# A change to a kernel

A Trainium2 kernel in Tile. Each change is traced through the code before it is run; then its result is given, and at the end why.

## The kernel

This version passes the check below. Parts that the changes do not touch are left out, as marked.

~~~python
from contextlib import ExitStack
import numpy as np
import concourse.bacc as bacc
import concourse.bass as bass
import concourse.tile as tile
from concourse import mybir
from concourse._compat import with_exitstack
from concourse.bass_utils import run_bass_kernel_spmd
F32 = mybir.dt.float32
AF = mybir.ActivationFunctionType
ALU = mybir.AluOpType
AX = mybir.AxisListType
PSUM = bass.MemoryType.PSUM
DRAM = bass.MemoryType.DRAM
P = 128
LN_EPS = 1e-5
RMS_EPS = 1e-6
L2_EPS2 = 1e-24
MIN_LOG_DECAY = -110.0
KC = 4
Q = 32
NQ = P // Q
GH = 4
PE1 = P + 1
def constant_table():
    i = np.arange(P)
    t, s = i[:, None], i[None, :]
    parts = {
        "identx": t == np.arange(-1, P)[None, :],
        "upto": t <= s,
        "before": t < s,
    }
    where, at = {}, 0
    for name, a in parts.items():
        where[name] = (at, at + a.shape[1])
        at += a.shape[1]
    return np.concatenate([a.astype(np.float32) for a in parts.values()], axis=1), where
@with_exitstack
def adaln_block(
# ... lines 40 to 49 left out
    a_log: bass.AP,
    norm_w: bass.AP,
    w_gate: bass.AP,
    w_up: bass.AP,
    w_down: bass.AP,
    table: bass.AP,
    out: bass.AP,
    where: dict,
):
    nc = tc.nc
    NT, C = x.shape
    CC = C // P
    B = c_t.shape[2]
    T = NT // B
    NCH = T // P
    NTILE = NT // P
    NK = w_heads.shape[0]
    NV = 2 * NK
    NS = 2 * NCH
    NBP = B // 2
    FF = w_gate.shape[1]
    FC = FF // P
    WI = 2 * 640
    assert C == 256 and T == 256 and B % 2 == 0 and NK % GH == 0
    keep = ctx.enter_context(tc.tile_pool(name="keep", bufs=1))
    small = ctx.enter_context(tc.tile_pool(name="small", bufs=4))
    dram = ctx.enter_context(tc.tile_pool(name="dram", bufs=2, space=DRAM))
    ps_in = ctx.enter_context(tc.tile_pool(name="ps_in", bufs=2, space=PSUM))
    ps_inv = ctx.enter_context(tc.tile_pool(name="ps_inv", bufs=3, space=PSUM))
    ps_mix = ctx.enter_context(tc.tile_pool(name="ps_mix", bufs=3, space=PSUM))
    def bank(pool, shape, name):
        return pool.tile(shape, F32, tag=pool.name, name=name)
    consts = keep.tile([P, table.shape[1]], F32, name="consts")
# ... lines 83 to 85 left out
    ident = identx[:, 1:PE1]
    halves = keep.tile([P, 16], F32, name="halves")
    nc.vector.memset(halves, 0.5)
    minus_halves = keep.tile([P, 16], F32, name="minus_halves")
    nc.vector.memset(minus_halves, -0.5)
    def rsqrt(out, in_):
        n = in_.shape[1]
        nc.gpsimd.tensor_tensor(out=out, in0=in_, in1=minus_halves[:, :n], op=ALU.pow)
    x_v = x.rearrange("(n p) c -> p n c", p=P)
    sc_t = keep.tile([P, CC, B], F32, name="sc_t")
    nc.scalar.dma_start(out=sc_t, in_=c_t)
    wmod_v = wmod.rearrange("(k p) (m c) -> p k m c", p=P, m=6)
    conv_sb = keep.tile([P, NK, 4, KC], F32, name="conv_sb")
    nc.scalar.dma_start(out=conv_sb, in_=conv_w)
    norm = keep.tile([P, 1], F32, name="norm")
    nc.scalar.dma_start(out=norm, in_=norm_w)
    nc.scalar.activation(sc_t, sc_t, AF.Silu)
    mod_t = keep.tile([P, 4, CC, B], F32, name="mod_t")
    beta = keep.tile([P, NTILE, NV], F32, name="beta")
    g_in = keep.tile([P, B, NV], F32, name="g_in")
    g_ex = keep.tile([P, B, NV], F32, name="g_ex")
    h_dram = [dram.tile([P, CC, 2 * T], F32, name=f"h_dram{i}", bufs=1) for i in range(NBP)]
    d_dram = dram.tile([NK, B, NCH, 2, PE1], F32, name="d_dram", bufs=1)
    y_dram = [dram.tile([P, 2 * NCH, C], F32, name=f"y_dram{i}", bufs=1) for i in range(NBP)]
    def normed(pool, src, n, tag):
        stats = small.tile([P, n, 6], F32, tag=f"stats{tag}", name=f"stats{tag}")
        mv = small.tile([P, n, 2], F32, tag=f"mv{tag}", name=f"mv{tag}")
        for i in range(n):
            nc.vector.bn_stats(stats[:, i, :], src[:, i, :])
            nc.vector.bn_aggr(mv[:, i, :], stats[:, i, :])
        rstd = small.tile([P, n], F32, tag=f"rstd{tag}", name=f"rstd{tag}")
        nc.vector.tensor_scalar_add(rstd, mv[:, :, 1], LN_EPS)
        rsqrt(rstd, rstd)
        xn = pool.tile([P, n, C], F32, tag=f"xn{tag}", name=f"xn{tag}")
        for i in range(n):
            nc.vector.tensor_scalar(
                xn[:, i, :], src[:, i, :], mv[:, i, 0:1], rstd[:, i : i + 1], ALU.subtract, ALU.mult
            )
        return xn
    def modulated(xn, b, dst, m):
        ps = bank(ps_mix, [P, CC, NCH, P], "ps_h")
        for k in range(CC):
            for i in range(NCH):
                nc.tensor.transpose(ps[:, k, i, :], xn[:, i, k * P : (k + 1) * P], ident)
        for k in range(CC):
            nc.scalar.activation(
                dst[:, k, :],
                ps[:, k].rearrange("p i t -> p (i t)"),
                AF.Identity,
                bias=mod_t[:, m, k, b : b + 1],
                scale=mod_t[:, m + 1, k, b : b + 1],
            )
    with tc.tile_pool(name="start", bufs=2) as start:
        x_sb = start.tile([P, NTILE, C], F32, name="x_sb", bufs=1)
        for b in range(B):
            nc.sync.dma_start(out=x_sb[:, 2 * b : 2 * b + 2, :], in_=x_v[:, 2 * b : 2 * b + 2, :])
        h_t = start.tile([P, CC, NT], F32, name="h_t", bufs=1)
        log_d = start.tile([P, NTILE, NV], F32, name="log_d", bufs=1)
        wmod_ss = start.tile([P, CC, 4, C], F32, name="wmod_ss", bufs=1)
# ... lines 145 to 147 left out
        wba = start.tile([P, CC, 2 * NV], F32, name="wba", bufs=1)
        nc.scalar.dma_start(out=wba, in_=w_ba)
        bias_bc = start.tile([P, NV], F32, name="bias_bc", bufs=1)
        nc.scalar.dma_start(out=bias_bc, in_=dt_bias.partition_broadcast(P))
        rate = start.tile([P, NV], F32, name="rate", bufs=1)
# ... lines 153 to 167 left out
        for b in range(B):
            xn = normed(start, x_sb[:, 2 * b : 2 * b + 2, :], NCH, "a")
            modulated(xn, b, h_t[:, :, b * T : (b + 1) * T], 0)
            if b % 2:
                nc.sync.dma_start(out=h_dram[b // 2], in_=h_t[:, :, (b - 1) * T : (b + 1) * T])
        b_pre = start.tile([P, NTILE, NV], F32, name="b_pre", bufs=1)
        a_pre = start.tile([P, NTILE, NV], F32, name="a_pre", bufs=1)
# ... lines 175 to 196 left out
        y = start.tile([P, NTILE, NV], F32, name="sp_y", bufs=1)
        w = start.tile([P, NTILE, NV], F32, name="sp_w", bufs=1)
        r = start.tile([P, NTILE, NV], F32, name="sp_r", bufs=1)
        nc.scalar.activation(y, a_pre, AF.Abs)
        nc.scalar.activation(y, y, AF.Exp, scale=-1.0)
# ... lines 202 to 217 left out
        ld_odd = start.tile([P, B, NV], F32, name="ld_odd", bufs=1)
        nc.vector.tensor_copy(ld_odd, ld2)
        for mask, dst in (("upto", g_in), ("before", g_ex)):
# ... lines 221 to 230 left out
        dec = start.tile([P, NTILE, NV], F32, name="dec", bufs=1)
        nc.scalar.activation(dec, log_d, AF.Exp)
        nc.vector.memset(dec[0:1], 0.0)
        d_rows = start.tile([NV, NTILE, PE1], F32, name="d_rows", bufs=1)
# ... lines 235 to 244 left out
    with ExitStack() as scope:
        rec_pool = scope.enter_context(tc.tile_pool(name="rec", bufs=6))
        two = scope.enter_context(tc.tile_pool(name="two", bufs=2))
        single = scope.enter_context(tc.tile_pool(name="single", bufs=1))
        mixp = scope.enter_context(tc.tile_pool(name="mixp", bufs=4))
        t_inv = [single.tile([P, 2 * NS, P], F32, name=f"t_inv{i}") for i in range(2)]
        x_even = single.tile([P, 2 * NS, 2 * Q], F32, name="x_even")
        y_odd = single.tile([P, 2 * NS, Q], F32, name="y_odd")
        x_top = single.tile([2 * Q, 2 * NS, 2 * Q], F32, name="x_top")
        w_low = single.tile([P, 2 * NS, P], F32, name="w_low")
        for t in (*t_inv, x_even, y_odd, x_top, w_low):
            nc.gpsimd.memset(t, 0.0)
        def convolved(dst, ps, taps):
            nc.scalar.activation(dst, ps, AF.Copy, scale=taps[:, KC - 1 : KC])
            late = mixp.tile([P, 2, T], F32, tag="late", name="late", bufs=2)
            nc.scalar.activation(
                late[:, :, KC - 1 :], ps[:, :, : T - KC + 1], AF.Copy, scale=taps[:, 0:1]
            )
            for d in range(1, KC - 1):
                nc.vector.scalar_tensor_tensor(
                    out=dst[:, :, d:],
                    in0=ps[:, :, : T - d],
                    scalar=taps[:, KC - 1 - d : KC - d],
                    in1=dst[:, :, d:],
                    op0=ALU.mult,
                    op1=ALU.add,
                )
            nc.gpsimd.tensor_tensor(
                out=dst[:, :, KC - 1 :], in0=dst[:, :, KC - 1 :], in1=late[:, :, KC - 1 :], op=ALU.add
            )
        def projected(w, h_bp, name):
            ps = bank(ps_in, [P, 2, T], name)
            for k in range(CC):
                nc.tensor.matmul(
                    ps.rearrange("p b t -> p (b t)"),
                    lhsT=w[k],
                    rhs=h_bp[:, k, :],
                    start=(k == 0),
                    stop=(k == CC - 1),
                )
            return ps
        def norms2(src, name):
            n2 = small.tile([P, 2, NCH], F32, tag=name, name=name)
# ... lines 288 to 291 left out
            for i in range(2):
                for n in range(NCH):
                    junk = mixp.tile([P, P], F32, tag="junk", name="junk", bufs=2)
# ... lines 295 to 299 left out
        def stage_a(kh, bp, hp, wk, h_bp, scr):
            rec = {"kh": kh, "bp": bp, "hp": hp, "h": h_bp}
            dbc = two.tile([P, 2, NS * PE1], F32, tag="dbc", name="dbc")
            nc.sync.dma_start(
# ... lines 304 to 308 left out
            k_t = rec_pool.tile([P, 2, T], F32, tag="k_t", name="k_t")
# ... lines 310 to 314 left out
            nk = small.tile([P, 2 * NCH], F32, tag="nk", name="nk", bufs=7)
# ... lines 316 to 318 left out
            rk2 = small.tile([P, 2 * NCH], F32, tag="rk2", name="rk2")
            nc.vector.reciprocal(rk2, n2f)
            bk = small.tile([P, 2 * NCH, 2], F32, tag="bk", name="bk")
# ... lines 322 to 327 left out
            diag = single.tile([P, 2 * NS, PE1], F32, tag="diag", name="diag")
# ... lines 329 to 335 left out
            e = rec_pool.tile([P, 2, NS, PE1], F32, tag="e", name="e")
# ... lines 337 to 351 left out
            a_t = rec_pool.tile([P, 2, NS, P], F32, tag="a_t", name="a_t")
# ... lines 353 to 367 left out
        def stage_b(scr, scr_x, scr_y):
            blk = single.tile([P, Q, Q], F32, tag="blk", name="blk")
            nc.sync.dma_start(out=blk, in_=scr)
            xb = single.tile([P, Q, Q], F32, tag="xb", name="xb")
# ... lines 372 to 374 left out
            for j in range(1, Q - 1):
                m = Q - 1 - j
                tmp = single.tile([P, m, j], F32, tag="tmp", name="tmp", bufs=2)
# ... lines 378 to 391 left out
        def prepare(kh, bp, h_bp, wh):
            cv = two.tile([P, 3, 2, T], F32, tag="cv", name="cv")
# ... lines 394 to 398 left out
            gz = two.tile([P, 2, NCH, 2, P], F32, tag="gz", name="gz")
# ... lines 400 to 412 left out
            eps_q = small.tile([P, 2 * NCH], F32, tag="eps_q", name="eps_q")
            nc.vector.tensor_scalar_mul(eps_q, n2.rearrange("p i n -> p (i n)"), RMS_EPS)
            return cv, gz, eps_q
        def levels(rec, scr_x, scr_y, tt):
# ... lines 417 to 419 left out
            for q in range(NQ):
                rows, cols = slice(q * Q, (q + 1) * Q), slice(q * Q, (q + 1) * Q)
                nc.sync.dma_start(out=tt[rows, :, cols], in_=yv[hp, q])
                if q % 2:
                    nc.sync.dma_start(out=y_odd[rows], in_=yv[hp, q])
                else:
                    half = slice(q * Q // 2, q * Q // 2 + Q)
                    nc.sync.dma_start(out=x_even[rows, :, half], in_=xv[hp, q])
                if q < 2:
                    nc.sync.dma_start(out=x_top[rows, :, cols], in_=xv[hp, q])
            a_f = rec["a"].rearrange("p i s t -> p (i s) t")
            NP = 2 * NS
            ps = bank(ps_inv, [P, NP, 2 * Q], "ps_w")
            for s in range(NP):
                nc.tensor.matmul(ps[:, s, :], lhsT=a_f[:, s, :], rhs=x_even[:, s, :], start=True, stop=True)
            nc.vector.tensor_copy(w_low[Q : 2 * Q, :, 0:Q], ps[Q : 2 * Q, :, 0:Q])
            nc.scalar.copy(w_low[3 * Q :, :, 2 * Q : 3 * Q], ps[3 * Q :, :, Q : 2 * Q])
            yield
            ps = bank(ps_inv, [P, NP, Q], "ps_t")
            for s in range(NP):
                nc.tensor.matmul(ps[:, s, :], lhsT=w_low[:, s, :], rhs=y_odd[:, s, :], start=True, stop=True)
            nc.vector.tensor_scalar_mul(tt[0:Q, :, Q : 2 * Q], ps[0:Q], -1.0)
            nc.scalar.activation(tt[2 * Q : 3 * Q, :, 3 * Q :], ps[2 * Q : 3 * Q], AF.Copy, scale=-1.0)
            low = mixp.tile([Q, NP, Q], F32, tag="low", name="low", bufs=1)
# ... lines 444 to 450 left out
            for s in range(NP):
                nc.tensor.matmul(
                    ps[:, s, :], lhsT=a_f[0 : 2 * Q, s, :], rhs=x_top[:, s, :], start=True, stop=True
                )
            w2 = single.tile([P, NP, 2 * Q], F32, tag="w2", name="w2")
            nc.scalar.copy(w2[2 * Q :], ps[2 * Q :])
            yield
            ps = bank(ps_inv, [2 * Q, NP, 2 * Q], "ps_t2")
            for s in range(NP):
                nc.tensor.matmul(
                    ps[:, s, :],
                    lhsT=w2[2 * Q :, s, :],
# ... lines 463 to 468 left out
        def attend(rec, i, cv, gz, eps_q, tt, og_t):
# ... lines 470 to 480 left out
            vn = two.tile([P, NCH, 2, P], F32, tag="vn", name="vn")
# ... lines 482 to 493 left out
            aq = two.tile([P, NCH, 2, P], F32, tag="aq", name="aq")
# ... lines 495 to 500 left out
            cross = two.tile([P, 2, 2, P], F32, tag="cross", name="cross")
# ... lines 502 to 507 left out
            u0 = two.tile([P, 2, P], F32, tag="u", name="u0")
            nc.scalar.copy(u0, ps_u)
            yield
            o = two.tile([P, NCH, 2, P], F32, tag="o", name="o")
# ... lines 512 to 517 left out
            rr = two.tile([P, 2, P], F32, tag="rr", name="rr")
# ... lines 519 to 538 left out
            u1 = two.tile([P, 2, P], F32, tag="u", name="u1")
# ... lines 540 to 545 left out
            ss = small.tile([P, NCH, 2], F32, tag="ss", name="ss")
            for n in range(NCH):
                for h in range(2):
                    junk = mixp.tile([P, P], F32, tag="junk", name="junk", bufs=2)
# ... lines 550 to 560 left out
            rs = small.tile([P, NS], F32, tag="rs", name="rs")
            rsqrt(rs, ss.rearrange("p n h -> p (n h)"))
            gate = gz[:, i]
            nc.gpsimd.tensor_tensor(
                out=gate,
                in0=gate,
                in1=rs.rearrange("p (n h) -> p n h", h=2)[:, :, :, None].to_broadcast([P, NCH, 2, P]),
                op=ALU.mult,
            )
            og = mixp.tile([P, NCH, 2, P], F32, tag="og", name="og", bufs=2)
            nc.vector.tensor_tensor(out=og, in0=o, in1=gate, op=ALU.mult)
# ... lines 572 to 576 left out
            nc.scalar.activation(og_t, ps_g, AF.Copy, scale=norm)
        def shares(ya, first, og_p, wo):
            for i in range(2):
                ps_y = bank(ps_mix, [P, NCH, C], "ps_y")
# ... lines 581 to 596 left out
        def tokens(bp):
            if bp not in h_now:
                h_now[bp] = two.tile([P, CC, 2 * T], F32, tag="h_bp", name=f"h_bp{bp}")
                nc.sync.dma_start(out=h_now[bp], in_=h_dram[bp])
            return h_now[bp]
        groups = [(bp, k0) for bp in range(NBP) for k0 in range(0, NK, GH)]
        def ahead(g, recs, scratch):
            bp, k0 = groups[g]
            scr = dram.tile([P, Q, Q], F32, tag="scr", name="scr")
            scr_x = dram.tile([P, Q, Q], F32, tag="scr_x", name="scr_x")
            scr_y = dram.tile([P, Q, Q], F32, tag="scr_y", name="scr_y")
            scratch[:] = scr_x, scr_y
            h_bp = tokens(bp)
            wk = two.tile([P, GH, CC, P], F32, tag="wk", name="wk")
            nc.scalar.dma_start(out=wk, in_=w_keys[k0 // GH])
            for hp in range(GH):
                for rec in stage_a(k0 + hp, bp, hp, wk, h_bp, scr):
                    if not recs or recs[-1] is not rec:
                        recs.append(rec)
                    yield 3.0
            for _ in stage_b(scr, scr_x, scr_y):
                yield 1.0
        def all_of(gen):
            for _ in gen:
                pass
# ... lines 622 to 624 left out
        ya = og_p = wo = None
        waiting = iter(())
        for g, (bp, k0) in enumerate(groups):
            if k0 == 0:
                ya = two.tile([P, 2 * NCH, C], F32, tag="ya", name="ya")
# ... lines 630 to 632 left out
            for hp in range(GH):
                rec = recs[hp]
                wh = two.tile([P, WI], F32, tag="wh", name="wh")
# ... lines 636 to 639 left out
                if hp % 2 == 0:
                    turns.append(waiting)
                    og_p = two.tile([P, 2, 2, NCH, 2, P], F32, tag="og_p", name="og_p", bufs=1)
                    wo = two.tile([P, 2, 2, C], F32, tag="wo", name="wo", bufs=1)
# ... lines 644 to 648 left out
                    )
                    waiting = shares(ya, k0 + hp == 0, og_p, wo)
                second = [attend(rec, i, *shared, tt, og_p[:, hp % 2, i]) for i in range(2)]
                while turns or second:
# ... lines 653 to 661 left out
            all_of(background)
            if k0 + GH == NK:
                all_of(waiting)
                nc.sync.dma_start(out=y_dram[bp], in_=ya)
            recs, scratch = next_recs, next_scratch
    wpool = ctx.enter_context(tc.tile_pool(name="weights", bufs=1))
    wmod_gates = wpool.tile([P, CC, 2, C], F32, name="wmod_gates")
    for k in range(CC):
        nc.scalar.dma_start(out=wmod_gates[:, k], in_=wmod_v[:, k, 2:6:3, :])
    wg = wpool.tile([P, CC, FF], F32, name="wg")
    nc.sync.dma_start(out=wg, in_=w_gate.rearrange("(k p) f -> p k f", p=P))
    wu = wpool.tile([P, CC, FF], F32, name="wu")
    nc.scalar.dma_start(out=wu, in_=w_up.rearrange("(k p) f -> p k f", p=P))
    wd = wpool.tile([P, FC, C], F32, name="wd")
    nc.sync.dma_start(out=wd, in_=w_down.rearrange("(k p) c -> p k c", p=P))
    fp = ctx.enter_context(tc.tile_pool(name="ffn", bufs=2))
    out_v = out.rearrange("(n p) c -> p n c", p=P)
    for b in range(B):
        sc_b = fp.tile([P, CC, P], F32, tag="sc_b", name="sc_b")
        nc.vector.tensor_copy(sc_b, sc_t[:, :, b : b + 1].to_broadcast([P, CC, P]))
        ps = bank(ps_mix, [P, 2, C], "ps_gate")
        for k in range(CC):
            nc.tensor.matmul(
                ps.rearrange("p m c -> p (m c)"),
                lhsT=sc_b[:, k, :],
                rhs=wmod_gates[:, k].rearrange("p m c -> p (m c)"),
                start=(k == 0),
                stop=(k == CC - 1),
            )
        gab = fp.tile([P, 2, C], F32, tag="gab", name="gab")
        sgn = fp.tile([P, 2, C], F32, tag="sgn", name="sgn")
        nc.scalar.activation(gab, ps, AF.Abs)
        nc.vector.tensor_scalar_max(gab, gab, 0.25)
        nc.vector.tensor_scalar(sgn, ps, 0.0, 2.0, ALU.is_ge, ALU.mult)
        nc.vector.scalar_tensor_tensor(
            out=gab, in0=sgn, scalar=-1.0, in1=gab, op0=ALU.add, op1=ALU.mult
        )
        y_b = fp.tile([P, NCH, C], F32, tag="y_b", name="y_b")
        nc.sync.dma_start(out=y_b, in_=y_dram[b // 2][:, b % 2 * NCH : (b % 2 + 1) * NCH, :])
        x_b = fp.tile([P, NCH, C], F32, tag="x_b", name="x_b")
        nc.scalar.dma_start(out=x_b, in_=x_v[:, 2 * b : 2 * b + 2, :])
        x1 = fp.tile([P, NCH, C], F32, tag="x1", name="x1")
        nc.vector.tensor_tensor(
            out=x1, in0=y_b, in1=gab[:, 0:1, :].to_broadcast([P, NCH, C]), op=ALU.mult
        )
        nc.vector.tensor_tensor(out=x1, in0=x1, in1=x_b, op=ALU.add)
        xn = normed(fp, x1, NCH, "b")
        h2 = fp.tile([P, CC, T], F32, tag="h2", name="h2")
        modulated(xn, b, h2, 2)
        for n in range(NCH):
            hid = fp.tile([P, FF], F32, tag="hid", name="hid")
            for f0 in range(0, FF, 512):
                pair = []
                for wt, pool in ((wg, ps_in), (wu, ps_inv)):
                    ps = bank(pool, [P, 512], "ps_ff")
                    for k in range(CC):
                        nc.tensor.matmul(
                            ps,
                            lhsT=h2[:, k, n * P : (n + 1) * P],
                            rhs=wt[:, k, f0 : f0 + 512],
                            start=(k == 0),
                            stop=(k == CC - 1),
                        )
                    pair.append(ps)
                nc.scalar.activation(hid[:, f0 : f0 + 512], pair[0], AF.Silu)
                nc.vector.tensor_tensor(
                    out=hid[:, f0 : f0 + 512], in0=hid[:, f0 : f0 + 512], in1=pair[1], op=ALU.mult
                )
            mag = fp.tile([P, FF // 4, 4], F32, tag="mag", name="mag")
            nc.scalar.activation(mag.rearrange("p g i -> p (g i)"), hid, AF.Abs)
            c1 = fp.tile([P, FF // 4, 3], F32, tag="c1", name="c1")
            c2 = fp.tile([P, FF // 4, 2], F32, tag="c2", name="c2")
            c3 = fp.tile([P, FF // 4, 1], F32, tag="c3", name="c3")
            for lag, cmp in ((1, c1), (2, c2), (3, c3)):
                nc.vector.tensor_tensor(
                    out=cmp, in0=mag[:, :, : 4 - lag], in1=mag[:, :, lag:], op=ALU.is_ge
                )
            d = fp.tile([P, FF // 4, 4], F32, tag="d", name="d")
            nc.vector.tensor_tensor(out=d[:, :, 0:1], in0=c1[:, :, 0:1], in1=c3, op=ALU.add)
            nc.vector.tensor_tensor(
                out=d[:, :, 1:3], in0=c1[:, :, 1:3], in1=c1[:, :, 0:2], op=ALU.subtract
            )
            nc.vector.scalar_tensor_tensor(
                out=d[:, :, 3:4], in0=c1[:, :, 2:3], scalar=-1.0, in1=c3, op0=ALU.mult, op1=ALU.subtract
            )
            nc.vector.tensor_tensor(out=d[:, :, 0:2], in0=d[:, :, 0:2], in1=c2, op=ALU.add)
            nc.vector.tensor_tensor(out=d[:, :, 2:4], in0=d[:, :, 2:4], in1=c2, op=ALU.subtract)
            hid_v = hid.rearrange("p (g i) -> p g i", i=4)
            hs = fp.tile([P, FF], F32, tag="hs", name="hs")
            hs_v = hs.rearrange("p (g i) -> p g i", i=4)
            for e in range(4):
                nc.vector.scalar_tensor_tensor(
                    out=hs_v[:, :, e],
                    in0=d[:, :, e],
                    scalar=1.5 - e,
                    in1=hid_v[:, :, e],
                    op0=ALU.is_ge,
                    op1=ALU.mult,
                )
            hs_t = fp.tile([P, FC, P], F32, tag="hs_t", name="hs_t")
            for f0 in range(0, FC, 4):
                ps = bank(ps_mix, [P, 4, P], "ps_ht")
                for f in range(4):
                    nc.tensor.transpose(ps[:, f, :], hs[:, (f0 + f) * P : (f0 + f + 1) * P], ident)
                nc.scalar.copy(hs_t[:, f0 : f0 + 4, :], ps)
            ps = bank(ps_mix, [P, C], "ps_out")
            for f in range(FC):
                nc.tensor.matmul(
                    ps, lhsT=hs_t[:, f, :], rhs=wd[:, f, :], start=(f == 0), stop=(f == FC - 1)
                )
            res = fp.tile([P, C], F32, tag="res", name="res")
            nc.vector.tensor_tensor(out=res, in0=gab[:, 1, :], in1=ps, op=ALU.mult)
            nc.vector.tensor_tensor(out=res, in0=res, in1=x1[:, n, :], op=ALU.add)
            nc.sync.dma_start(out=out_v[:, 2 * b + n, :], in_=res)
def by_partition(a):
    return a.reshape(-1, P, a.shape[1]).transpose(1, 0, 2)
def kernel(**inputs):
    get = {k: np.asarray(v) for k, v in inputs.items()}
    x = get["L0_attn_x"]
    B, T, C = x.shape
    conv_w = get["L0_attn_conv_w"]
    w_qkv, w_z = get["L0_attn_W_qkv"], get["L0_attn_W_z"]
    NV = get["L0_attn_W_b"].shape[0]
    NK = NV // 2
    def per_head(a):
        r = a.reshape(4 * NK, P, -1)
        return np.stack([r[NK : 2 * NK], r[:NK], r[2 * NK :: 2], r[2 * NK + 1 :: 2]], axis=1)
    by_head = per_head(w_qkv)
    w_k = by_head[:, 0].transpose(2, 0, 1).reshape(C // P, P, NK // GH, GH, P).transpose(2, 1, 3, 0, 4)
    rows = np.concatenate([by_head[:, 1:].reshape(NK, 3 * P, C), w_z.reshape(NK, 2 * P, C)], axis=1)
    w_in = rows.transpose(0, 2, 1).reshape(NK, C // P, P, 5 * P).transpose(0, 2, 1, 3)
    w_o = get["L0_attn_W_out"].T.reshape(NK, 2, P, C).transpose(0, 2, 1, 3)
    w_heads = np.concatenate([w_in.reshape(NK, P, -1), w_o.reshape(NK, P, -1)], axis=2)
    table, where = constant_table()
    arrays = {
        "x": x.reshape(B * T, C),
        "c_t": by_partition(get["L0_c"].T),
        "wmod": get["L0_wmod"],
        "w_keys": w_k,
        "w_heads": w_heads,
        "w_ba": by_partition(np.concatenate([get["L0_attn_W_b"], get["L0_attn_W_a"]], axis=0).T),
        "conv_w": per_head(conv_w).transpose(2, 0, 1, 3),
        "dt_bias": get["L0_attn_dt_bias"],
        "a_log": get["L0_attn_A_log"],
        "norm_w": get["L0_attn_norm_w"].reshape(P, 1),
        "w_gate": get["L0_ffn_w_gate"],
        "w_up": get["L0_ffn_w_up"],
        "w_down": get["L0_ffn_w_down"],
        "table": table,
    }
    nc = bacc.Bacc("TRN2", target_bir_lowering=False, num_devices=1)
    sent, args = {}, {}
    for name, a in arrays.items():
        a = np.ascontiguousarray(a)
        sent[f"in_{name}"] = a
        args[name] = nc.dram_tensor(f"in_{name}", a.shape, mybir.dt.from_np(a.dtype), kind="ExternalInput").ap()
    args["out"] = nc.dram_tensor("out_0", (B * T, C), F32, kind="ExternalOutput").ap()
    with tile.TileContext(nc, schedule_with_timeline_sim=True) as tc:
        adaln_block(tc, **args, where=where)
    r = run_bass_kernel_spmd(nc, [sent], core_ids=[0])
    return r.results[0]["out_0"].reshape(B, T, C)
~~~

## The check

Each version is built for the chip and then run in the instruction-level simulator with its race detector on. The run must end, and the outputs must be finite and agree with the reference within bounds. A version can fail by a data race, a semaphore race, a deadlock, NaN or inf, wrong values, a read of memory that it has not written, or a refusal by the build. The simulator fills memory that was never written with NaN and refuses most reads of bytes that still belong to an earlier tile. Tile gives a tile its slot at its first write; tiles of one tag take their slots in the order in which the code first writes them, while other ready work may be reordered; a deadlock over slots is found when the kernel is built.

## Change 1, to the kernel above

~~~diff
--- before.py
+++ after.py
@@ -49,8 +49,7 @@
     dt_bias: bass.AP,
     a_log: bass.AP,
     norm_w: bass.AP,
-    w_gate: bass.AP,
-    w_up: bass.AP,
+    w_ff: bass.AP,
     w_down: bass.AP,
     table: bass.AP,
     out: bass.AP,
@@ -67,8 +66,7 @@
     NV = 2 * NK
     NS = 2 * NCH
     NBP = B // 2
-    FF = w_gate.shape[1]
-    FC = FF // P
+    NG = w_ff.shape[0]
     WI = 2 * 640
     assert C == 256 and T == 256 and B % 2 == 0 and NK % GH == 0
     keep = ctx.enter_context(tc.tile_pool(name="keep", bufs=1))
@@ -104,9 +102,10 @@
     beta = keep.tile([P, NTILE, NV], F32, name="beta")
     g_in = keep.tile([P, B, NV], F32, name="g_in")
     g_ex = keep.tile([P, B, NV], F32, name="g_ex")
+    y_of = [keep.tile([P, 2 * NCH, C], F32, name=f"y{i}") for i in range(2)]
     h_dram = [dram.tile([P, CC, 2 * T], F32, name=f"h_dram{i}", bufs=1) for i in range(NBP)]
     d_dram = dram.tile([NK, B, NCH, 2, PE1], F32, name="d_dram", bufs=1)
-    y_dram = [dram.tile([P, 2 * NCH, C], F32, name=f"y_dram{i}", bufs=1) for i in range(NBP)]
+    gate_dram = dram.tile([B, 2, C], F32, name="gate_dram", bufs=1)
     def normed(pool, src, n, tag):
         stats = small.tile([P, n, 6], F32, tag=f"stats{tag}", name=f"stats{tag}")
         mv = small.tile([P, n, 2], F32, tag=f"mv{tag}", name=f"mv{tag}")
@@ -123,9 +122,10 @@
             )
         return xn
     def modulated(xn, b, dst, m):
-        ps = bank(ps_mix, [P, CC, NCH, P], "ps_h")
+        n = xn.shape[1]
+        ps = bank(ps_mix, [P, CC, n, P], "ps_h")
         for k in range(CC):
-            for i in range(NCH):
+            for i in range(n):
                 nc.tensor.transpose(ps[:, k, i, :], xn[:, i, k * P : (k + 1) * P], ident)
         for k in range(CC):
             nc.scalar.activation(
@@ -135,6 +135,98 @@
                 bias=mod_t[:, m, k, b : b + 1],
                 scale=mod_t[:, m + 1, k, b : b + 1],
             )
+    out_v = out.rearrange("(n p) c -> p n c", p=P)
+    def feed_forward(pool, b, n, y_all, w_bufs=3):
+        x1 = pool.tile([P, 1, C], F32, tag="x1", name="x1")
+        nc.sync.dma_start(out=x1, in_=x_v[:, NCH * b + n : NCH * b + n + 1, :])
+        gate = pool.tile([P, C], F32, tag="gate", name="gate")
+        nc.sync.dma_start(out=gate, in_=gate_dram[b, 0].partition_broadcast(P))
+        yield
+        yg = pool.tile([P, C], F32, tag="tokens", name="yg")
+        nc.vector.tensor_tensor(out=yg, in0=y_all[:, b % 2 * NCH + n, :], in1=gate, op=ALU.mult)
+        nc.vector.tensor_tensor(out=x1[:, 0, :], in0=x1[:, 0, :], in1=yg, op=ALU.add)
+        gate = pool.tile([P, C], F32, tag="gate", name="gate")
+        nc.sync.dma_start(out=gate, in_=gate_dram[b, 1].partition_broadcast(P))
+        xn = normed(pool, x1, 1, "b")
+        yield
+        h2 = pool.tile([P, CC, P], F32, tag="h2", name="h2")
+        modulated(xn, b, h2, 2)
+        yield
+        hid = pool.tile([P, NG, 4, P], F32, tag="hid", name="hid")
+        for j in range(NG):
+            hj = hid[:, j]
+            for i in range(0, 4, 2):
+                ps = bank(ps_inv, [P, 2, 2, P], "ps_ff")
+                for a in range(2):
+                    w = pool.tile([P, CC, 2, P], F32, tag="w_ff", name="w_ff", bufs=w_bufs)
+                    nc.sync.dma_start(out=w, in_=w_ff[j, i // 2, a])
+                    for l in range(2):
+                        for k in range(CC):
+                            nc.tensor.matmul(
+                                ps[:, a, l, :],
+                                lhsT=w[:, k, l, :],
+                                rhs=h2[:, k, :],
+                                start=(k == 0),
+                                stop=(k == CC - 1),
+                            )
+                nc.scalar.activation(hj[:, i : i + 2], ps[:, 0], AF.Silu)
+                nc.vector.tensor_tensor(
+                    out=hj[:, i : i + 2], in0=hj[:, i : i + 2], in1=ps[:, 1], op=ALU.mult
+                )
+                yield
+            mag = pool.tile([P, 4, P], F32, tag="mag", name="mag")
+            nc.scalar.activation(mag, hj, AF.Abs)
+            yield
+            c1 = pool.tile([P, 3, P], F32, tag="c1", name="c1")
+            c2 = pool.tile([P, 2, P], F32, tag="c2", name="c2")
+            c3 = pool.tile([P, 1, P], F32, tag="c3", name="c3")
+            for lag, cmp in ((1, c1), (2, c2), (3, c3)):
+                nc.vector.tensor_tensor(
+                    out=cmp, in0=mag[:, : 4 - lag], in1=mag[:, lag:], op=ALU.is_ge
+                )
+            yield
+            d = mag
+            nc.vector.tensor_tensor(out=d[:, 0:1], in0=c1[:, 0:1], in1=c3, op=ALU.add)
+            nc.vector.scalar_tensor_tensor(
+                out=d[:, 1:3], in0=c1[:, 1:3], scalar=1.0, in1=c1[:, 0:2], op0=ALU.add, op1=ALU.subtract
+            )
+            nc.vector.scalar_tensor_tensor(
+                out=d[:, 3:4], in0=c1[:, 2:3], scalar=-1.0, in1=c3, op0=ALU.mult, op1=ALU.subtract
+            )
+            nc.vector.tensor_tensor(out=d[:, 0:2], in0=d[:, 0:2], in1=c2, op=ALU.add)
+            nc.vector.scalar_tensor_tensor(
+                out=d[:, 2:4], in0=d[:, 2:4], scalar=1.0, in1=c2, op0=ALU.add, op1=ALU.subtract
+            )
+            yield
+            for i, m, least in ((0, 3, 1.5), (3, 1, -0.5)):
+                nc.vector.scalar_tensor_tensor(
+                    out=hj[:, i : i + m],
+                    in0=d[:, i : i + m],
+                    scalar=least,
+                    in1=hj[:, i : i + m],
+                    op0=ALU.is_ge,
+                    op1=ALU.mult,
+                )
+            yield
+        ps = bank(ps_inv, [P, C], "ps_out")
+        for j in range(NG):
+            for i in range(0, 4, 2):
+                w = pool.tile([P, 2, C], F32, tag="w_ff", name="w_dn", bufs=w_bufs)
+                nc.sync.dma_start(out=w, in_=w_down[j, i // 2])
+                for l in range(2):
+                    nc.tensor.matmul(
+                        ps,
+                        lhsT=hid[:, j, i + l, :],
+                        rhs=w[:, l, :],
+                        start=(j + i + l == 0),
+                        stop=(j == NG - 1 and i + l == 3),
+                    )
+        res = pool.tile([P, C], F32, tag="tokens", name="res")
+        nc.vector.tensor_tensor(out=res, in0=gate, in1=ps, op=ALU.mult)
+        nc.vector.tensor_tensor(out=res, in0=res, in1=x1[:, 0, :], op=ALU.add)
+        nc.sync.dma_start(out=out_v[:, NCH * b + n, :], in_=res)
+        yield
+    FEED_STEPS = 3 + 6 * NG + 1
     with tc.tile_pool(name="start", bufs=2) as start:
         x_sb = start.tile([P, NTILE, C], F32, name="x_sb", bufs=1)
         for b in range(B):
@@ -165,6 +257,27 @@
         nc.vector.tensor_copy(mod_t, ps_m)
         for m in (1, 3):
             nc.vector.tensor_scalar_add(mod_t[:, m], mod_t[:, m], 1.0)
+        wmod_gates = start.tile([P, CC, 2, C], F32, name="wmod_gates", bufs=1)
+        for k in range(CC):
+            nc.scalar.dma_start(out=wmod_gates[:, k], in_=wmod_v[:, k, 2:6:3, :])
+        ps = bank(ps_mix, [B, 2, C], "ps_gate")
+        for k in range(CC):
+            nc.tensor.matmul(
+                ps.rearrange("b m c -> b (m c)"),
+                lhsT=sc_t[:, k, :],
+                rhs=wmod_gates[:, k].rearrange("p m c -> p (m c)"),
+                start=(k == 0),
+                stop=(k == CC - 1),
+            )
+        gates = start.tile([B, 2, C], F32, name="gates", bufs=1)
+        sgn = start.tile([B, 2, C], F32, name="sgn", bufs=1)
+        nc.scalar.activation(gates, ps, AF.Abs)
+        nc.vector.tensor_scalar_max(gates, gates, 0.25)
+        nc.vector.tensor_scalar(sgn, ps, 0.0, 2.0, ALU.is_ge, ALU.mult)
+        nc.vector.scalar_tensor_tensor(
+            out=gates, in0=sgn, scalar=-1.0, in1=gates, op0=ALU.add, op1=ALU.mult
+        )
+        nc.sync.dma_start(out=gate_dram, in_=gates)
         for b in range(B):
             xn = normed(start, x_sb[:, 2 * b : 2 * b + 2, :], NCH, "a")
             modulated(xn, b, h_t[:, :, b * T : (b + 1) * T], 0)
@@ -244,23 +357,20 @@
             )
     with ExitStack() as scope:
         rec_pool = scope.enter_context(tc.tile_pool(name="rec", bufs=6))
+        feed_pool = scope.enter_context(tc.tile_pool(name="feed", bufs=1))
         two = scope.enter_context(tc.tile_pool(name="two", bufs=2))
         single = scope.enter_context(tc.tile_pool(name="single", bufs=1))
         mixp = scope.enter_context(tc.tile_pool(name="mixp", bufs=4))
         t_inv = [single.tile([P, 2 * NS, P], F32, name=f"t_inv{i}") for i in range(2)]
-        x_even = single.tile([P, 2 * NS, 2 * Q], F32, name="x_even")
-        y_odd = single.tile([P, 2 * NS, Q], F32, name="y_odd")
-        x_top = single.tile([2 * Q, 2 * NS, 2 * Q], F32, name="x_top")
-        w_low = single.tile([P, 2 * NS, P], F32, name="w_low")
-        for t in (*t_inv, x_even, y_odd, x_top, w_low):
+        a_sub = single.tile([2 * Q, 2 * NS, 2 * Q], F32, name="a_sub")
+        top_low = single.tile([P, 2 * NS, 2 * Q], F32, name="top_low")
+        x_top, w2 = top_low[0 : 2 * Q], top_low[2 * Q :]
+        w_odd = single.tile([2 * Q, 2 * NS, 2 * Q], F32, name="w_odd")
+        for t in (*t_inv, a_sub, top_low, w_odd):
             nc.gpsimd.memset(t, 0.0)
         def convolved(dst, ps, taps):
             nc.scalar.activation(dst, ps, AF.Copy, scale=taps[:, KC - 1 : KC])
-            late = mixp.tile([P, 2, T], F32, tag="late", name="late", bufs=2)
-            nc.scalar.activation(
-                late[:, :, KC - 1 :], ps[:, :, : T - KC + 1], AF.Copy, scale=taps[:, 0:1]
-            )
-            for d in range(1, KC - 1):
+            for d in range(1, KC):
                 nc.vector.scalar_tensor_tensor(
                     out=dst[:, :, d:],
                     in0=ps[:, :, : T - d],
@@ -269,9 +379,6 @@
                     op0=ALU.mult,
                     op1=ALU.add,
                 )
-            nc.gpsimd.tensor_tensor(
-                out=dst[:, :, KC - 1 :], in0=dst[:, :, KC - 1 :], in1=late[:, :, KC - 1 :], op=ALU.add
-            )
         def projected(w, h_bp, name):
             ps = bank(ps_in, [P, 2, T], name)
             for k in range(CC):
@@ -299,7 +406,7 @@
             return n2
         def stage_a(kh, bp, hp, wk, h_bp, scr):
             rec = {"kh": kh, "bp": bp, "hp": hp, "h": h_bp}
-            dbc = two.tile([P, 2, NS * PE1], F32, tag="dbc", name="dbc")
+            dbc = single.tile([P, 2, NS * PE1], F32, tag="dbc", name="dbc")
             nc.sync.dma_start(
                 out=dbc,
                 in_=d_dram[kh, 2 * bp : 2 * bp + 2]
@@ -349,7 +456,7 @@
                     kc = k_t[:, i, n * P : (n + 1) * P]
                     nc.tensor.matmul(ps[:, i * NCH + n, :], lhsT=kc, rhs=kc, start=True, stop=True)
             yield rec
-            a_t = rec_pool.tile([P, 2, NS, P], F32, tag="a_t", name="a_t")
+            a_t = rec_pool.tile([P, 2, NS, P], F32, tag="a_t", name="a_t", bufs=5)
             rec["a"] = a_t
             for i in range(2):
                 nc.vector.tensor_tensor(
@@ -417,29 +524,34 @@
             hp = rec["hp"]
             xv = scr_x.rearrange("(g s q) a b -> g q a s b", g=GH, q=NQ)
             yv = scr_y.rearrange("(g s q) a b -> g q a s b", g=GH, q=NQ)
+            a_f = rec["a"].rearrange("p i s t -> p (i s) t")
+            NP = 2 * NS
+            x_even = single.tile([2 * Q, 2 * NS, Q], F32, tag="x_even", name="x_even")
+            y_odd = single.tile([2 * Q, 2 * NS, Q], F32, tag="y_odd", name="y_odd")
             for q in range(NQ):
                 rows, cols = slice(q * Q, (q + 1) * Q), slice(q * Q, (q + 1) * Q)
                 nc.sync.dma_start(out=tt[rows, :, cols], in_=yv[hp, q])
+                half = slice(q // 2 * Q, (q // 2 + 1) * Q)
                 if q % 2:
-                    nc.sync.dma_start(out=y_odd[rows], in_=yv[hp, q])
+                    nc.sync.dma_start(out=y_odd[half], in_=yv[hp, q])
                 else:
-                    half = slice(q * Q // 2, q * Q // 2 + Q)
-                    nc.sync.dma_start(out=x_even[rows, :, half], in_=xv[hp, q])
+                    nc.sync.dma_start(
+                        out=a_sub[half, :, half], in_=a_f[rows, :, (q + 1) * Q : (q + 2) * Q]
+                    )
+                    nc.sync.dma_start(out=x_even[half], in_=xv[hp, q])
                 if q < 2:
                     nc.sync.dma_start(out=x_top[rows, :, cols], in_=xv[hp, q])
-            a_f = rec["a"].rearrange("p i s t -> p (i s) t")
-            NP = 2 * NS
-            ps = bank(ps_inv, [P, NP, 2 * Q], "ps_w")
+            ps = bank(ps_inv, [2 * Q, NP, Q], "ps_w")
             for s in range(NP):
-                nc.tensor.matmul(ps[:, s, :], lhsT=a_f[:, s, :], rhs=x_even[:, s, :], start=True, stop=True)
-            nc.vector.tensor_copy(w_low[Q : 2 * Q, :, 0:Q], ps[Q : 2 * Q, :, 0:Q])
-            nc.scalar.copy(w_low[3 * Q :, :, 2 * Q : 3 * Q], ps[3 * Q :, :, Q : 2 * Q])
-            yield
-            ps = bank(ps_inv, [P, NP, Q], "ps_t")
+                nc.tensor.matmul(ps[:, s, :], lhsT=a_sub[:, s, :], rhs=x_even[:, s, :], start=True, stop=True)
+            nc.vector.tensor_copy(w_odd[0:Q, :, 0:Q], ps[0:Q])
+            nc.scalar.copy(w_odd[Q:, :, Q:], ps[Q:])
+            yield
+            ps = bank(ps_inv, [2 * Q, NP, Q], "ps_t")
             for s in range(NP):
-                nc.tensor.matmul(ps[:, s, :], lhsT=w_low[:, s, :], rhs=y_odd[:, s, :], start=True, stop=True)
+                nc.tensor.matmul(ps[:, s, :], lhsT=w_odd[:, s, :], rhs=y_odd[:, s, :], start=True, stop=True)
             nc.vector.tensor_scalar_mul(tt[0:Q, :, Q : 2 * Q], ps[0:Q], -1.0)
-            nc.scalar.activation(tt[2 * Q : 3 * Q, :, 3 * Q :], ps[2 * Q : 3 * Q], AF.Copy, scale=-1.0)
+            nc.scalar.activation(tt[2 * Q : 3 * Q, :, 3 * Q :], ps[Q:], AF.Copy, scale=-1.0)
             low = mixp.tile([Q, NP, Q], F32, tag="low", name="low", bufs=1)
             nc.vector.transpose(
                 low.rearrange("p s t -> p (s t)"),
@@ -450,16 +562,19 @@
             ps = bank(ps_inv, [P, NP, 2 * Q], "ps_w2")
             for s in range(NP):
                 nc.tensor.matmul(
-                    ps[:, s, :], lhsT=a_f[0 : 2 * Q, s, :], rhs=x_top[:, s, :], start=True, stop=True
-                )
-            w2 = single.tile([P, NP, 2 * Q], F32, tag="w2", name="w2")
-            nc.scalar.copy(w2[2 * Q :], ps[2 * Q :])
+                    ps[2 * Q :, s, :],
+                    lhsT=a_f[0 : 2 * Q, s, 2 * Q :],
+                    rhs=x_top[:, s, :],
+                    start=True,
+                    stop=True,
+                )
+            nc.scalar.copy(w2, ps[2 * Q :])
             yield
             ps = bank(ps_inv, [2 * Q, NP, 2 * Q], "ps_t2")
             for s in range(NP):
                 nc.tensor.matmul(
                     ps[:, s, :],
-                    lhsT=w2[2 * Q :, s, :],
+                    lhsT=w2[:, s, :],
                     rhs=tt[2 * Q :, s, 2 * Q :],
                     start=True,
                     stop=True,
@@ -560,15 +675,17 @@
             )
             rs = small.tile([P, NS], F32, tag="rs", name="rs")
             rsqrt(rs, ss.rearrange("p n h -> p (n h)"))
-            gate = gz[:, i]
-            nc.gpsimd.tensor_tensor(
-                out=gate,
-                in0=gate,
-                in1=rs.rearrange("p (n h) -> p n h", h=2)[:, :, :, None].to_broadcast([P, NCH, 2, P]),
-                op=ALU.mult,
-            )
             og = mixp.tile([P, NCH, 2, P], F32, tag="og", name="og", bufs=2)
-            nc.vector.tensor_tensor(out=og, in0=o, in1=gate, op=ALU.mult)
+            for n in range(NCH):
+                for h in range(2):
+                    nc.vector.scalar_tensor_tensor(
+                        out=og[:, n, h, :],
+                        in0=o[:, n, h, :],
+                        scalar=rs[:, 2 * n + h : 2 * n + h + 1],
+                        in1=gz[:, i, n, h, :],
+                        op0=ALU.mult,
+                        op1=ALU.mult,
+                    )
             yield
             ps_g = bank(ps_mix, [P, NCH, 2, P], "ps_gt")
             for n in range(NCH):
@@ -607,8 +724,8 @@
             scr_y = dram.tile([P, Q, Q], F32, tag="scr_y", name="scr_y")
             scratch[:] = scr_x, scr_y
             h_bp = tokens(bp)
-            wk = two.tile([P, GH, CC, P], F32, tag="wk", name="wk")
-            nc.scalar.dma_start(out=wk, in_=w_keys[k0 // GH])
+            wk = single.tile([P, GH, CC, P], F32, tag="wk", name="wk")
+            nc.sync.dma_start(out=wk, in_=w_keys[k0 // GH])
             for hp in range(GH):
                 for rec in stage_a(k0 + hp, bp, hp, wk, h_bp, scr):
                     if not recs or recs[-1] is not rec:
@@ -622,14 +739,16 @@
         work = 3.0 * 4 * GH + Q
         recs, scratch = [], []
         all_of(ahead(0, recs, scratch))
-        ya = og_p = wo = None
+        og_p = wo = None
         waiting = iter(())
+        units = []
         for g, (bp, k0) in enumerate(groups):
-            if k0 == 0:
-                ya = two.tile([P, 2 * NCH, C], F32, tag="ya", name="ya")
+            ya = y_of[bp % 2]
             next_recs, next_scratch = [], []
             background = ahead(g + 1, next_recs, next_scratch) if g + 1 < len(groups) else iter(())
             done, rounds, total = 0.0, 0, 12 * GH
+            feed = units.pop(0) if units else iter(())
+            fed = 0
             for hp in range(GH):
                 rec = recs[hp]
                 wh = two.tile([P, WI], F32, tag="wh", name="wh")
@@ -659,122 +778,26 @@
                         if step is None:
                             break
                         done += step
+                    while fed < FEED_STEPS * rounds / total:
+                        fed += 1
+                        next(feed, None)
             all_of(background)
+            all_of(feed)
             if k0 + GH == NK:
                 all_of(waiting)
-                nc.sync.dma_start(out=y_dram[bp], in_=ya)
+                waiting = iter(())
+                if bp + 1 < NBP:
+                    units = [feed_forward(feed_pool, 2 * bp + j // NCH, j % NCH, ya) for j in range(2 * NCH)]
             recs, scratch = next_recs, next_scratch
-    wpool = ctx.enter_context(tc.tile_pool(name="weights", bufs=1))
-    wmod_gates = wpool.tile([P, CC, 2, C], F32, name="wmod_gates")
-    for k in range(CC):
-        nc.scalar.dma_start(out=wmod_gates[:, k], in_=wmod_v[:, k, 2:6:3, :])
-    wg = wpool.tile([P, CC, FF], F32, name="wg")
-    nc.sync.dma_start(out=wg, in_=w_gate.rearrange("(k p) f -> p k f", p=P))
-    wu = wpool.tile([P, CC, FF], F32, name="wu")
-    nc.scalar.dma_start(out=wu, in_=w_up.rearrange("(k p) f -> p k f", p=P))
-    wd = wpool.tile([P, FC, C], F32, name="wd")
-    nc.sync.dma_start(out=wd, in_=w_down.rearrange("(k p) c -> p k c", p=P))
-    fp = ctx.enter_context(tc.tile_pool(name="ffn", bufs=2))
-    out_v = out.rearrange("(n p) c -> p n c", p=P)
-    for b in range(B):
-        sc_b = fp.tile([P, CC, P], F32, tag="sc_b", name="sc_b")
-        nc.vector.tensor_copy(sc_b, sc_t[:, :, b : b + 1].to_broadcast([P, CC, P]))
-        ps = bank(ps_mix, [P, 2, C], "ps_gate")
-        for k in range(CC):
-            nc.tensor.matmul(
-                ps.rearrange("p m c -> p (m c)"),
-                lhsT=sc_b[:, k, :],
-                rhs=wmod_gates[:, k].rearrange("p m c -> p (m c)"),
-                start=(k == 0),
-                stop=(k == CC - 1),
-            )
-        gab = fp.tile([P, 2, C], F32, tag="gab", name="gab")
-        sgn = fp.tile([P, 2, C], F32, tag="sgn", name="sgn")
-        nc.scalar.activation(gab, ps, AF.Abs)
-        nc.vector.tensor_scalar_max(gab, gab, 0.25)
-        nc.vector.tensor_scalar(sgn, ps, 0.0, 2.0, ALU.is_ge, ALU.mult)
-        nc.vector.scalar_tensor_tensor(
-            out=gab, in0=sgn, scalar=-1.0, in1=gab, op0=ALU.add, op1=ALU.mult
-        )
-        y_b = fp.tile([P, NCH, C], F32, tag="y_b", name="y_b")
-        nc.sync.dma_start(out=y_b, in_=y_dram[b // 2][:, b % 2 * NCH : (b % 2 + 1) * NCH, :])
-        x_b = fp.tile([P, NCH, C], F32, tag="x_b", name="x_b")
-        nc.scalar.dma_start(out=x_b, in_=x_v[:, 2 * b : 2 * b + 2, :])
-        x1 = fp.tile([P, NCH, C], F32, tag="x1", name="x1")
-        nc.vector.tensor_tensor(
-            out=x1, in0=y_b, in1=gab[:, 0:1, :].to_broadcast([P, NCH, C]), op=ALU.mult
-        )
-        nc.vector.tensor_tensor(out=x1, in0=x1, in1=x_b, op=ALU.add)
-        xn = normed(fp, x1, NCH, "b")
-        h2 = fp.tile([P, CC, T], F32, tag="h2", name="h2")
-        modulated(xn, b, h2, 2)
-        for n in range(NCH):
-            hid = fp.tile([P, FF], F32, tag="hid", name="hid")
-            for f0 in range(0, FF, 512):
-                pair = []
-                for wt, pool in ((wg, ps_in), (wu, ps_inv)):
-                    ps = bank(pool, [P, 512], "ps_ff")
-                    for k in range(CC):
-                        nc.tensor.matmul(
-                            ps,
-                            lhsT=h2[:, k, n * P : (n + 1) * P],
-                            rhs=wt[:, k, f0 : f0 + 512],
-                            start=(k == 0),
-                            stop=(k == CC - 1),
-                        )
-                    pair.append(ps)
-                nc.scalar.activation(hid[:, f0 : f0 + 512], pair[0], AF.Silu)
-                nc.vector.tensor_tensor(
-                    out=hid[:, f0 : f0 + 512], in0=hid[:, f0 : f0 + 512], in1=pair[1], op=ALU.mult
-                )
-            mag = fp.tile([P, FF // 4, 4], F32, tag="mag", name="mag")
-            nc.scalar.activation(mag.rearrange("p g i -> p (g i)"), hid, AF.Abs)
-            c1 = fp.tile([P, FF // 4, 3], F32, tag="c1", name="c1")
-            c2 = fp.tile([P, FF // 4, 2], F32, tag="c2", name="c2")
-            c3 = fp.tile([P, FF // 4, 1], F32, tag="c3", name="c3")
-            for lag, cmp in ((1, c1), (2, c2), (3, c3)):
-                nc.vector.tensor_tensor(
-                    out=cmp, in0=mag[:, :, : 4 - lag], in1=mag[:, :, lag:], op=ALU.is_ge
-                )
-            d = fp.tile([P, FF // 4, 4], F32, tag="d", name="d")
-            nc.vector.tensor_tensor(out=d[:, :, 0:1], in0=c1[:, :, 0:1], in1=c3, op=ALU.add)
-            nc.vector.tensor_tensor(
-                out=d[:, :, 1:3], in0=c1[:, :, 1:3], in1=c1[:, :, 0:2], op=ALU.subtract
-            )
-            nc.vector.scalar_tensor_tensor(
-                out=d[:, :, 3:4], in0=c1[:, :, 2:3], scalar=-1.0, in1=c3, op0=ALU.mult, op1=ALU.subtract
-            )
-            nc.vector.tensor_tensor(out=d[:, :, 0:2], in0=d[:, :, 0:2], in1=c2, op=ALU.add)
-            nc.vector.tensor_tensor(out=d[:, :, 2:4], in0=d[:, :, 2:4], in1=c2, op=ALU.subtract)
-            hid_v = hid.rearrange("p (g i) -> p g i", i=4)
-            hs = fp.tile([P, FF], F32, tag="hs", name="hs")
-            hs_v = hs.rearrange("p (g i) -> p g i", i=4)
-            for e in range(4):
-                nc.vector.scalar_tensor_tensor(
-                    out=hs_v[:, :, e],
-                    in0=d[:, :, e],
-                    scalar=1.5 - e,
-                    in1=hid_v[:, :, e],
-                    op0=ALU.is_ge,
-                    op1=ALU.mult,
-                )
-            hs_t = fp.tile([P, FC, P], F32, tag="hs_t", name="hs_t")
-            for f0 in range(0, FC, 4):
-                ps = bank(ps_mix, [P, 4, P], "ps_ht")
-                for f in range(4):
-                    nc.tensor.transpose(ps[:, f, :], hs[:, (f0 + f) * P : (f0 + f + 1) * P], ident)
-                nc.scalar.copy(hs_t[:, f0 : f0 + 4, :], ps)
-            ps = bank(ps_mix, [P, C], "ps_out")
-            for f in range(FC):
-                nc.tensor.matmul(
-                    ps, lhsT=hs_t[:, f, :], rhs=wd[:, f, :], start=(f == 0), stop=(f == FC - 1)
-                )
-            res = fp.tile([P, C], F32, tag="res", name="res")
-            nc.vector.tensor_tensor(out=res, in0=gab[:, 1, :], in1=ps, op=ALU.mult)
-            nc.vector.tensor_tensor(out=res, in0=res, in1=x1[:, n, :], op=ALU.add)
-            nc.sync.dma_start(out=out_v[:, 2 * b + n, :], in_=res)
+    tail = ctx.enter_context(tc.tile_pool(name="tail", bufs=4))
+    units = [feed_forward(tail, B - 2 + j // NCH, j % NCH, y_of[(NBP - 1) % 2], 8) for j in range(2 * NCH)]
+    while units:
+        units = [u for u in units if next(u, units) is not units]
 def by_partition(a):
     return a.reshape(-1, P, a.shape[1]).transpose(1, 0, 2)
+def by_four(w):
+    C, F = w.shape
+    return w.reshape(C // P, P, F // (4 * P), P, 2, 2).transpose(2, 4, 1, 0, 5, 3)
 def kernel(**inputs):
     get = {k: np.asarray(v) for k, v in inputs.items()}
     x = get["L0_attn_x"]
@@ -792,6 +815,8 @@
     w_in = rows.transpose(0, 2, 1).reshape(NK, C // P, P, 5 * P).transpose(0, 2, 1, 3)
     w_o = get["L0_attn_W_out"].T.reshape(NK, 2, P, C).transpose(0, 2, 1, 3)
     w_heads = np.concatenate([w_in.reshape(NK, P, -1), w_o.reshape(NK, P, -1)], axis=2)
+    w_down = get["L0_ffn_w_down"]
+    w_down = w_down.reshape(w_down.shape[0] // (4 * P), P, 2, 2, C).transpose(0, 2, 1, 3, 4)
     table, where = constant_table()
     arrays = {
         "x": x.reshape(B * T, C),
@@ -804,9 +829,8 @@
         "dt_bias": get["L0_attn_dt_bias"],
         "a_log": get["L0_attn_A_log"],
         "norm_w": get["L0_attn_norm_w"].reshape(P, 1),
-        "w_gate": get["L0_ffn_w_gate"],
-        "w_up": get["L0_ffn_w_up"],
-        "w_down": get["L0_ffn_w_down"],
+        "w_ff": np.stack([by_four(get["L0_ffn_w_gate"]), by_four(get["L0_ffn_w_up"])], axis=2),
+        "w_down": w_down,
         "table": table,
     }
     nc = bacc.Bacc("TRN2", target_bir_lowering=False, num_devices=1)
~~~

### Trace

1. Diff, in order.
- Signature: `w_gate`, `w_up` become `w_ff`; `NG = w_ff.shape[0]` replaces `FF`, `FC`.
- `keep`: `y_of`, two [P,4,256] tiles. DRAM: `gate_dram` [B,2,C] replaces `y_dram`.
- `modulated`: `n = xn.shape[1]` instead of `NCH`.
- New generator `feed_forward`: tags x1, gate, tokens, h2, hid, w_ff, mag, c1–c3; banks from `ps_inv`; `FEED_STEPS`.
- `start`: `wmod_gates`, `ps_gate` [B,2,C], `gates`, `sgn`, a DMA to `gate_dram`.
- Recurrence pools: `a_sub`, `top_low` (holding `x_top` and `w2`), `w_odd`; `w_low` and `late` removed.
- `convolved`: one more vector tap; gpsimd add removed.
- `dbc`, `wk` in `single`; `wk` loads on the sync queue; `a_t` gets bufs=5.
- `levels`: packed 64-partition operands. `attend`: `og` by four fused ops.
- Group loop: `y_of`, `units`, `feed`. Tail pool of four units. Host: `by_four`, `w_down` relayout.

2. Host layout. `by_four` reshapes F to (j, p, h, l) and transposes to [j,h,c-partition,CC,l,p]. `np.stack(..., axis=2)` gives [j,h,a,P,CC,2,P], so `w_ff[j, i // 2, a]` is [P,CC,2,P], the shape of `w`. Hidden index is 4·(jP+p)+2h+l, so slot `i+l` is the member of a group of four. `w_down` becomes [j,h,P,2,C] with the same numbering. Both weights agree with `hid[:, j, i + l, :]`.

3. Do the shifted ranks still choose the same two of four? The old thresholds were 1.5, 0.5, -0.5, -1.5. Member 1 now carries +1, member 2 carries +1 from each of two ops, and member 3 carries +1. Tests `>= 1.5` on members 0..2 mean 1.5, 0.5, -0.5; `>= -0.5` on member 3 means -1.5. Equal. `d = mag` overwrites magnitudes only after all three comparisons have been emitted, so Tile orders those writes behind the reads.

4. Feed PSUM. `ps_ff` [P,2,2,P] is 512 fp32, exactly one 2 KiB bank. The four (a,l) groups run one after another, each k=0 with start, then k=1. The Trainium skill's PSUM page says a starting matmul clears written-bits for the whole bank but not the data; each earlier group is already finished, so nothing needs its bits. `ps_out` is one chain, started at j+i+l=0 and stopped at j=NG-1, i+l=3. It is [128 tokens, 256], matching `res`.

5. Feed slots with bufs=1. `gate` is allocated twice per unit; the first is last read by `yg`, before the second DMA in code. `yg` is done before `res` takes the tokens slot. `hid` of the next unit waits for the previous unit's down matmuls, which were emitted earlier. `w_ff` and `w_dn` both occupy 512 floats and are consumed within their segment. Every wait points backwards.

6. Yield count: three leading, then per j two halves plus mag, comparisons, d, select = 6, then one: `3 + 6 * NG + 1`. It matches.

7. Are all feed units consumed? Four units are created at the end of each bp, one popped per group, so NK/GH must be at least 4. NK is not printed; with fewer groups, units would be replaced unseen or skipped. No printed line shows NK below 16, so no fault can be derived. The tail covers batches B-2 and B-1 with `y_of[(NBP - 1) % 2]`.

8. Does `y_of` get overwritten early? bp+1 writes the other tile; bp+2 reuses the first after its units have been emitted (four groups assumed). Tile tracks the accesses. `shares` is partly left out, but `all_of(waiting)` precedes creation of the units, and feed reads come later.

9. `levels`, first product. a_sub[0:32,:,0:32] takes a_f rows 0–31, columns 32–63; q=2 gives half 32:64 from rows 64–95, columns 96–127. `x_even` halves hold x0 and x2. With zero off-diagonals from the memset, ps[0:32] is a01ᵀx0 and ps[32:64] is a23ᵀx2: the blocks the old code extracted from ps[Q:2Q,0:Q] and ps[3Q:,Q:2Q]. The DMA is SBUF to SBUF with both sides [32,8,32], partitions in dim 0.

10. Second product. `w_odd` is block diagonal, `y_odd` halves hold q=1 and q=3; ps[0:32] and ps[32:64] are the former ps[0:Q] and ps[2Q:3Q]. Scalar reads partitions 32–63 and writes tt at 64–95, both starting at a quadrant and 32 long. x_even and y_odd are fully written on every call: halves 0 and 1 each. Unwritten reads do not arise.

11. `ps_w2`: the matmul has K=64 on partitions 0–63 for both operands and M=64, output at 64–127. The TensorE page takes the column tile from the output start, and 64 is allowed. Only `ps[2 * Q :]` is copied. `w2 = top_low[2 * Q :]` starts at 64, as does `tt[2 * Q :]`. `x_top` occupies partitions 0–63 of the same tile, so no bytes overlap. The lines around `low` are left out.

12. Can `a_t` with five slots lock? Four current heads hold four; next head 0 takes the fifth; next head 3 needs current head 2 released. Background work is 3·16+32=80 units over 48 rounds, 1.67 per round. If `a_t` falls in the last of four segments, head 3 needs 45 done, near round 28. Levels of head 2 last reads `a_f` in its third segment, near round 27 if rounds are 12 per head. The margin is narrow, and turn lines are left out. Next head 1 (about round 13) and head 2 (about 20) follow levels 0 and 1 comfortably. No cycle is shown.

13. `dbc` and `wk` single: stage_a heads run in sequence and the next group's `ahead` starts after `all_of(background)`. Waits point backwards.

14. Tail, bufs=4, four units in rotation: x1, hid, mag, c1–c3 take four each; a fifth follows the same unit's finished use. Second gates follow the `yg` reads. Banks are used within one segment. No cycle.

15. `ps_gate`: lhsT `sc_t[:, k, :]` is [P,B], out [B,512], one bank. `gate_dram` is written whole before the reads, which Tile orders. `convolved` d=3 uses `taps[:, 0:1]`, the former `late` tap. `og` uses rs column 2n+h, the old ordering.

16. Space: feed costs about 16+2·NG KiB and y_of 8; removals give about 27 KiB (x/y/w buffers 3, late 4, dbc 4, wk 4, ya 8, a_t 4). `start` gains 8 besides. The total cannot be formed.

17. Weighing: no printed line yields a fault. The riskiest new access is `a_sub` feeding `ps_w`, closed by the memset and the `half`/`half` DMA. The residual risks are the five `a_t` slots, unprinted NK and space. A pass is forecast.

Verdict before the run: it passes the check (chance of passing: 77 in 100).

### Result

The version passed the check. It also gave the right result on a Trainium2 chip.

## Why change 1 passed

A near version deadlocked:

~~~text
DeadlockException: Deadlock detected!
Tile x1_23497 (needed by I-23498, InstDMACopy from kernel.py::141) is waiting for a slot of tag 'x1' (without tag= or offset=, a tile's tag is its name) of pool 'tail' (bufs=2); all of that tag's slots are held by x1_23489, x1_23493.
Tile gate_23536 (needed by I-23537, InstDMACopy from kernel.py::149) is waiting for a slot of tag 'gate' (without tag= or offset=, a tile's tag is its name) of pool 'tail' (bufs=2); all of that tag's slots are held by gate_23508, gate_23522.
[cut]
~~~

From that version to this one (the hunks that bear on the fault; 2 others are left out):

~~~diff
--- before.py
+++ after.py
@@ -155,13 +155,14 @@
         hid = pool.tile([P, NG, 4, P], F32, tag="hid", name="hid")
         for j in range(NG):
-            pair = [bank(ps_inv, [P, 4, P], f"ps_ff{a}") for a in range(2)]
+            hj = hid[:, j]
             for i in range(0, 4, 2):
+                ps = bank(ps_inv, [P, 2, 2, P], "ps_ff")
                 for a in range(2):
-                    w = pool.tile([P, CC, 2, P], F32, tag="w_ff", name="w_ff", bufs=3)
+                    w = pool.tile([P, CC, 2, P], F32, tag="w_ff", name="w_ff", bufs=w_bufs)
                     nc.sync.dma_start(out=w, in_=w_ff[j, i // 2, a])
                     for l in range(2):
                         for k in range(CC):
                             nc.tensor.matmul(
-                                pair[a][:, i + l, :],
+                                ps[:, a, l, :],
                                 lhsT=w[:, k, l, :],
                                 rhs=h2[:, k, :],
@@ -169,8 +170,9 @@
                                 stop=(k == CC - 1),
                             )
+                nc.scalar.activation(hj[:, i : i + 2], ps[:, 0], AF.Silu)
+                nc.vector.tensor_tensor(
+                    out=hj[:, i : i + 2], in0=hj[:, i : i + 2], in1=ps[:, 1], op=ALU.mult
+                )
                 yield
-            hj = hid[:, j]
-            nc.scalar.activation(hj, pair[0], AF.Silu)
-            nc.vector.tensor_tensor(out=hj, in0=hj, in1=pair[1], op=ALU.mult)
             mag = pool.tile([P, 4, P], F32, tag="mag", name="mag")
             nc.scalar.activation(mag, hj, AF.Abs)
@@ -788,6 +790,6 @@
                     units = [feed_forward(feed_pool, 2 * bp + j // NCH, j % NCH, ya) for j in range(2 * NCH)]
             recs, scratch = next_recs, next_scratch
-    tail = ctx.enter_context(tc.tile_pool(name="tail", bufs=2))
-    units = [feed_forward(tail, B - 2 + j // NCH, j % NCH, y_of[(NBP - 1) % 2]) for j in range(2 * NCH)]
+    tail = ctx.enter_context(tc.tile_pool(name="tail", bufs=4))
+    units = [feed_forward(tail, B - 2 + j // NCH, j % NCH, y_of[(NBP - 1) % 2], 8) for j in range(2 * NCH)]
     while units:
         units = [u for u in units if next(u, units) is not units]
~~~

The easiest place to break is the closing loop `units = [u for u in units if next(u, units) is not units]`, which advances four units in turn. Each unit keeps `x1` from its first segment to the final `res` add, so the tag needs four slots. `tail` has `bufs=4`.

The near version had `bufs=2`. Its message shows `x1_23497` waiting while `x1_23489` and `x1_23493` hold both slots, likely the third unit behind the first two. `gate_23536` likewise waits behind `gate_23508` and `gate_23522`, likely the first two units' second gates, which live until `res`. Those two units cannot finish first: tiles of one tag are first written in code order, so the first unit's later `w_ff` and `mag` tiles come after the third unit's, whose users need its missing `x1`. That rule comes from the stated Tile behaviour; the message names the slots.

The near version also held two `ps_inv` banks per unit across a `yield`: eight wanted from a pool of three. One `ps_ff` bank, consumed by Silu and the multiply before the `yield`, removes that. The shown part of the message names no bank, and `bufs=4` with the old pair was not run.

The trace in hindsight. Step 14 decided it: four slots for four rotating units, and banks consumed within one segment; step 4 supplies the single-bank count. Step 17 names `a_sub` as the riskiest access, while the near version failed at the `tail` slots that step 14 had closed. Steps 7, 12 and 16 left doubts: NK was not printed, the turn lines and stage_a are partly left out, and the space total could not be formed. The pass settles that the build fits and that five `a_t` slots do not deadlock; the correct output makes too few groups per pair unlikely.

To carry over. When generators that allocate from one Tile pool are advanced in rotation, count for each tag the tiles held across a yield, PSUM banks included, times the number of live generators, and compare that with `bufs`.
